# Rescheduling the overlap of the next batch's adapter layer with the current batch's MLP: stage offsets, transpose evacuation, residual and bias placement

A Trainium2 kernel in raw Bass, reviewed for correctness before it was run.

## The reference

~~~python
import numpy as np
import jax
import jax.numpy as jnp
def _softmax(x, axis=-1):
    return jax.nn.softmax(x, axis=axis)
def _gelu(x):
    return jax.nn.gelu(x, approximate=True)
def _silu(x):
    return jax.nn.silu(x)
def _sigmoid(x):
    return jax.nn.sigmoid(x)
def _layernorm(x, axis=-1, eps=1e-05):
    m = jnp.mean(x, axis=axis, keepdims=True)
    v = jnp.var(x, axis=axis, keepdims=True)
    return (x - m) / jnp.sqrt(v + eps)
def _scatter_add(tgt, idx, src, axis=0):
    return tgt.at[idx].add(src)
def _segment_sum(src, seg, n):
    return jax.ops.segment_sum(src, seg, n)
kernel_name = 'mk_cond_resid_d2_seqx_r2_c74ad0'
def setup_inputs(seed: int=0):
    np.random.seed(seed)
    _w = jnp.asarray
    def _rec_inputs():
        import jax
        import jax.numpy as jnp
        _rk = jax.random.key(seed)
        x = -7.109e-05 + 0.9999 * jax.random.normal(jax.random.fold_in(_rk, 1), (16, 512, 512), jnp.float32)
        _lenS = 512 - jax.random.randint(jax.random.fold_in(_rk, 7), (16,), 0, max(1, 512 // 4) + 1, jnp.int32)
        _lenS2 = 512 - jax.random.randint(jax.random.fold_in(_rk, 8), (16,), 0, max(1, 512 // 4) + 1, jnp.int32)
        itok_B_0_8 = jax.random.randint(jax.random.fold_in(_rk, 11), (16,), 0, 9, jnp.int32)
        itok_B_0_7 = jax.random.randint(jax.random.fold_in(_rk, 12), (16,), 0, 8, jnp.int32)
        return (x, itok_B_0_8, itok_B_0_7)
    x, itok_B_0_8, itok_B_0_7 = _rec_inputs()
    def _L0_cond_setup():
        import jax, jax.numpy as jnp
        import numpy as np
        LN_EPS = 1e-05
        key = jax.random.key(seed)
        ks = jax.random.split(key, 8)
        B, S, H, A, L = (32, 1024, 512, 128, 10)
        return {'hidden_states': jax.random.normal(ks[0], (B, S, H), dtype=jnp.float32), 'language_ids': jax.random.randint(ks[1], (B,), 0, L, dtype=jnp.int64), 'W1': jax.random.normal(ks[2], (L, H, A), dtype=jnp.float32) * (1.0 / np.sqrt(H)), 'b1': jnp.zeros((L, A), dtype=jnp.float32), 'W2': jax.random.normal(ks[3], (L, A, H), dtype=jnp.float32) * (1.0 / np.sqrt(A)), 'b2': jnp.zeros((L, H), dtype=jnp.float32), 'gamma': jnp.ones((L, H), dtype=jnp.float32), 'beta': jnp.zeros((L, H), dtype=jnp.float32)}
    _L0_cond_all = _L0_cond_setup()
    _L0_cond_in = {k: v for k, v in _L0_cond_all.items() if k in ('W1', 'b1', 'W2', 'b2', 'gamma', 'beta')}
    del _L0_cond_all
    def _L1_cond_setup():
        import jax, jax.numpy as jnp
        import numpy as np
        IN, HID, OUT, PART, E = (512, 2048, 512, 128, 8)
        B, N = (16, 1024)
        key = jax.random.key(seed)
        ks = jax.random.split(key, 8)
        s1 = 1.0 / np.sqrt(IN)
        s2 = 1.0 / np.sqrt(HID)
        return {'x': jax.random.normal(ks[0], (B, N, IN), dtype=jnp.float32), 'indices': jax.random.randint(ks[1], (B,), 0, E, dtype=jnp.int64), 'W1': jax.random.uniform(ks[2], (IN, HID), jnp.float32, -s1, s1), 'b1': jax.random.uniform(ks[3], (HID,), jnp.float32, -s1, s1), 'W2': jax.random.uniform(ks[4], (HID, OUT - PART), jnp.float32, -s2, s2), 'b2': jax.random.uniform(ks[5], (OUT - PART,), jnp.float32, -s2, s2), 'We': jax.random.uniform(ks[6], (E, HID, PART), jnp.float32, -s2, s2), 'be': jax.random.uniform(ks[7], (E, PART), jnp.float32, -s2, s2)}
    _L1_cond_all = _L1_cond_setup()
    _L1_cond_in = {k: v for k, v in _L1_cond_all.items() if k in ('W1', 'b1', 'W2', 'b2', 'We', 'be')}
    del _L1_cond_all
    return {'x': x, 'itok_B_0_8': itok_B_0_8, 'itok_B_0_7': itok_B_0_7, 'L0_cond_W1': _L0_cond_in['W1'], 'L0_cond_b1': _L0_cond_in['b1'], 'L0_cond_W2': _L0_cond_in['W2'], 'L0_cond_b2': _L0_cond_in['b2'], 'L0_cond_gamma': _L0_cond_in['gamma'], 'L0_cond_beta': _L0_cond_in['beta'], 'L1_cond_W1': _L1_cond_in['W1'], 'L1_cond_b1': _L1_cond_in['b1'], 'L1_cond_W2': _L1_cond_in['W2'], 'L1_cond_b2': _L1_cond_in['b2'], 'L1_cond_We': _L1_cond_in['We'], 'L1_cond_be': _L1_cond_in['be']}
def reference(x, itok_B_0_8, itok_B_0_7, L0_cond_W1, L0_cond_b1, L0_cond_W2, L0_cond_b2, L0_cond_gamma, L0_cond_beta, L1_cond_W1, L1_cond_b1, L1_cond_W2, L1_cond_b2, L1_cond_We, L1_cond_be):
    import jax
    import jax.numpy as jnp
    def _L0_cond_ref(hidden_states, language_ids, W1, b1, W2, b2, gamma, beta):
        import jax, jax.numpy as jnp
        import numpy as np
        LN_EPS = 1e-05
        w1 = W1[language_ids]
        w2 = W2[language_ids]
        h = jnp.einsum('bsh,bha->bsa', hidden_states, w1) + b1[language_ids][:, None, :]
        h = jax.nn.relu(h)
        adapted = jnp.einsum('bsa,bah->bsh', h, w2) + b2[language_ids][:, None, :]
        x = hidden_states + adapted
        mean = jnp.mean(x, axis=-1, keepdims=True)
        var = jnp.mean(jnp.square(x - mean), axis=-1, keepdims=True)
        normed = (x - mean) * jax.lax.rsqrt(var + LN_EPS)
        return normed * gamma[language_ids][:, None, :] + beta[language_ids][:, None, :]
    def _L1_cond_ref(x, indices, W1, b1, W2, b2, We, be):
        import jax, jax.numpy as jnp
        import numpy as np
        IN, HID, OUT, PART, E = (512, 2048, 512, 128, 8)
        B, N = (16, 1024)
        h = jax.nn.gelu(jnp.einsum('bni,ih->bnh', x, W1) + b1, approximate=False)
        shared_x = jnp.einsum('bnh,ho->bno', h, W2) + b2
        We_sel = We[indices]
        be_sel = be[indices]
        expert_x = jnp.einsum('bnh,bhp->bnp', h, We_sel) + be_sel[:, None, :]
        return jnp.concatenate([shared_x, expert_x], axis=-1)
    x = x + _L0_cond_ref(x, itok_B_0_8, L0_cond_W1, L0_cond_b1, L0_cond_W2, L0_cond_b2, L0_cond_gamma, L0_cond_beta)
    x = x + _L1_cond_ref(x, itok_B_0_7, L1_cond_W1, L1_cond_b1, L1_cond_W2, L1_cond_b2, L1_cond_We, L1_cond_be)
    return x
_drawn_inputs = setup_inputs
def setup_inputs(seed=0):
    import zlib
    import numpy as np
    out = dict(_drawn_inputs(seed))
    spreads = {'L0_cond_b1': (0.0, 0.1),
     'L0_cond_b2': (0.0, 0.1),
     'L0_cond_gamma': (1.0, 0.2),
     'L0_cond_beta': (0.0, 0.1)}
    factors = {'L1_cond_b1': 8.0, 'L1_cond_b2': 8.0, 'L1_cond_be': 8.0}
    for name, (base, spread) in spreads.items():
        noise = np.random.default_rng([zlib.crc32(name.encode()), seed]).standard_normal(out[name].shape)
        drawn = base * np.exp(spread * noise) if base else spread * noise
        out[name] = jnp.asarray(drawn.astype(out[name].dtype))
    for name, factor in factors.items():
        out[name] = (out[name] * factor).astype(out[name].dtype)
    return out
~~~

## The kernel before

This version passed the check below.

~~~python
import numpy as np
import concourse.bass as bass
from concourse import mybir
P = 128
class Batch:
    def __init__(self, reg, offset):
        self.reg, self.offset = reg, offset
    def index(self):
        return self.reg + self.offset
    def count(self, per_batch, extra):
        return self.reg * per_batch + (self.offset * per_batch + extra)
def build(nc, xT, x, lang, expert, a_w1, a_b1, a_w2, a_b2, a_gamma, a_beta,
          m_w1, m_b1, m_w2, m_b2, m_we, m_be, out):
    f32, f32r, i32 = mybir.dt.float32, mybir.dt.float32r, mybir.dt.int32
    ALU, ACT = mybir.AluOpType, mybir.ActivationFunctionType
    EPS = 1e-5
    BATCHES, TOK, D = x.shape
    HID = m_b1.shape[0] * m_b1.shape[1]
    SHARED, PART = m_w2.shape[1], m_we.shape[-1]
    LANGS, EXPERTS = a_w1.shape[0], m_we.shape[0]
    KC = D // P
    TT = TOK // P
    HC = HID // P
    LAG = 2
    PAIRS = HC // 2
    def sb(name, shape, dt=f32):
        return nc.alloc_sbuf_tensor(name, shape, dt)
    w1_hi, w1_lo = (sb(f"w1_{h}", [P, HC, KC, P], f32r) for h in ("hi", "lo"))
    w2_hi, w2_lo = (sb(f"w2_{h}", [P, HC, D], f32r) for h in ("hi", "lo"))
    x1T_hi, x1T_lo = (sb(f"x1T_{h}", [P, KC, TOK], f32r) for h in ("hi", "lo"))
    g_raw = sb("g_raw", [P, 2, TOK])
    g_hi, g_lo = (sb(f"g_{h}", [P, 2, TOK], f32r) for h in ("hi", "lo"))
    x1 = sb("x1", [P, TT, D])
    resid = sb("resid", [P, TT, D])
    expert_raw = sb("expert_raw", [P, 2, 2, PART])
    m_bias = sb("m_bias", [P, D])
    m_b1_sb = sb("m_b1_sb", [P, HC])
    xT_raw = sb("xT_raw", [P, 2, TOK])
    xT_hi, xT_lo = (sb(f"xT_{h}", [P, 2, TOK], f32r) for h in ("hi", "lo"))
    x_sb = sb("x_sb", [P, TT, D])
    u = sb("u", [P, 2, D])
    a_w_raw = sb("a_w_raw", [P, 2, D])
    aw1_hi, aw1_lo = (sb(f"aw1_{h}", [P, KC, P], f32r) for h in ("hi", "lo"))
    aw2_hi, aw2_lo = (sb(f"aw2_{h}", [P, D], f32r) for h in ("hi", "lo"))
    h0_raw = xT_raw[:, 0, :]
    h0_hi, h0_lo = (sb(f"h0_{h}", [P, TOK], f32r) for h in ("hi", "lo"))
    b2_bc, gamma_bc, beta_bc = (sb(n, [P, D]) for n in ("b2_bc", "gamma_bc", "beta_bc"))
    a_b1_sb = sb("a_b1_sb", [P, 1])
    stats = sb("stats", [P, 6])
    mean_var = sb("mean_var", [P, 2, 2])
    var_eps = sb("var_eps", [P, 2])
    rstd = sb("rstd", [P, 2])
    spare = sb("spare", [P, 1])
    ones = sb("ones", [P, 1, 1])
    minus_half = sb("minus_half", [P, 1])
    ident = sb("ident", [P, P])
    w_raw = resid
    up = [nc.alloc_psum_tensor(f"up{n}", [P, TOK], f32) for n in range(2)]
    down = [nc.alloc_psum_tensor(f"down{t}", [P, D], f32) for t in range(TT)]
    aux = [nc.alloc_psum_tensor(f"aux{n}", [P, TOK], f32) for n in range(2)]
    def sem(name):
        return nc.alloc_semaphore(name)
    in_xT = [sem(f"in_xT{n}") for n in range(2)]
    in_x = [sem(f"in_x{t}") for t in range(TT)]
    in_aw = [sem(f"in_aw{n}") for n in range(2)]
    in_vec, in_b1, in_mb, in_const = sem("in_vec"), sem("in_b1"), sem("in_mb"), sem("in_const")
    in_e = [sem(f"in_e{n}") for n in range(2)]
    in_w = [sem(f"in_w{n}") for n in range(4)]
    out_done = [sem(f"out_done{t}") for t in range(TT)]
    pe_up, pe_down, pe_y = sem("pe_up"), sem("pe_down"), sem("pe_y")
    pe_a1, pe_a2, pe_tr = sem("pe_a1"), sem("pe_a2"), sem("pe_tr")
    act_g, act_ghi, act_xhi = sem("act_g"), sem("act_ghi"), sem("act_xhi")
    act_h0, act_h0hi, act_x1hi = sem("act_h0"), sem("act_h0hi"), sem("act_x1hi")
    dve_glo, dve_xlo, dve_h0lo, dve_x1lo = sem("dve_glo"), sem("dve_xlo"), sem("dve_h0lo"), sem("dve_x1lo")
    dve_u, dve_st, dve_mv, dve_var, dve_nrm, dve_out = (
        sem(n) for n in ("dve_u", "dve_st", "dve_mv", "dve_var", "dve_nrm", "dve_out"))
    pool_c, pool_ident, pool_aw, pool_awh = sem("pool_c"), sem("pool_ident"), sem("pool_aw"), sem("pool_awh")
    pool_xb, pool_rstd, pool_gm, pool_x1, pool_res = (
        sem(n) for n in ("pool_xb", "pool_rstd", "pool_gm", "pool_x1", "pool_res"))
    pool_eh, pool_e = sem("pool_eh"), sem("pool_e")
    act_whi, dve_w = sem("act_whi"), sem("dve_w")
    def raw(ap):
        return ap.bitcast(f32)
    def three_passes(eng, bank, a_hi, a_lo, b_hi, b_lo, first, last):
        eng.matmul(bank, a_hi, b_hi, start=first, stop=False)
        eng.matmul(bank, a_hi, b_lo, start=False, stop=False)
        return eng.matmul(bank, a_lo, b_hi, start=False, stop=last)
    def pe_up_step(eng, i, j):
        if j >= 2:
            eng.wait_ge(act_g, i.count(HC, j - 1))
        eng.wait_ge(dve_w, 2 * j + 1)
        for k in range(KC):
            if j == 0:
                eng.wait_ge(dve_x1lo, i.count(KC, k + 1))
            last = three_passes(eng, up[j % 2][:, :], w1_hi[:, j, k, :], w1_lo[:, j, k, :],
                                x1T_hi[:, k, :], x1T_lo[:, k, :], k == 0, k == KC - 1)
        last.then_inc(pe_up, 1)
    def pe_down_step(eng, i, j):
        if j == 0:
            eng.wait_ge(dve_out, i.count(TT, 0))
        eng.wait_ge(dve_w, 2 * j + 2)
        if j % 2 == 0:
            eng.wait_ge(pool_e, i.count(PAIRS, j // 2 + 1))
        eng.wait_ge(dve_glo, i.count(HC, j + 1))
        for t in range(TT):
            s = slice(t * P, (t + 1) * P)
            last = three_passes(eng, down[t][:, :], g_hi[:, j % 2, s], g_lo[:, j % 2, s],
                                w2_hi[:, j, :], w2_lo[:, j, :], j == 0, j == HC - 1)
            if j == HC - 1:
                last.then_inc(pe_y, 1)
            elif t == TT - 1:
                last.then_inc(pe_down, 1)
    def pe_adapter_up(eng, m, k):
        if k == 0:
            eng.wait_ge(pool_aw, m.count(2, 1))
        eng.wait_ge(dve_xlo, m.count(KC, k + 1))
        three_passes(eng, aux[0][:, :], aw1_hi[:, k, :], aw1_lo[:, k, :], xT_hi[:, k % 2, :],
                     xT_lo[:, k % 2, :], k == 0, k == KC - 1).then_inc(pe_a1, 1)
    def pe_adapter_down(eng, m, t):
        if t == 0:
            eng.wait_ge(pool_aw, m.count(2, 2))
            eng.wait_ge(dve_h0lo, m.count(1, 1))
        if t >= 2:
            eng.wait_ge(dve_u, m.count(TT, t - 1))
        s = slice(t * P, (t + 1) * P)
        three_passes(eng, aux[(t + 1) % 2][:, :], h0_hi[:, s], h0_lo[:, s],
                     aw2_hi[:, :], aw2_lo[:, :], True, True).then_inc(pe_a2, 1)
    def pe_transpose(eng, m, c):
        if c == 0:
            eng.wait_ge(pool_x1, m.count(TT, TT))
        if c >= 2:
            eng.wait_ge(dve_x1lo, m.count(KC, c - 1))
        for t in range(TT):
            last = eng.transpose(aux[(c + 1) % 2][:, t * P:(t + 1) * P],
                                 x1[:, t, c * P:(c + 1) * P], ident[:, :])
        last.then_inc(pe_tr, 1)
    def act_gelu(eng, i, j):
        eng.wait_ge(pe_up, i.count(HC, j + 1))
        eng.wait_ge(dve_glo, i.count(HC, max(j - 1, 0)))
        eng.activation(g_raw[:, j % 2, :], up[j % 2][:, :], ACT.Gelu,
                       bias=m_b1_sb[:, j:j + 1]).then_inc(act_g, 1)
    def act_gelu_hi(eng, i, j):
        eng.wait_ge(act_g, i.count(HC, j + 1))
        if j >= 2:
            eng.wait_ge(pe_down, i.count(HC - 1, j - 1))
        else:
            eng.wait_ge(pe_y, i.count(TT, 0))
        eng.copy(g_hi[:, j % 2, :], g_raw[:, j % 2, :]).then_inc(act_ghi, 1)
    def weight_tiles(j, n):
        slot = (2 * j + n) % 4
        if n == 0:
            return (w_raw[:, slot, :],
                    *(w[:, j, :, :].rearrange("p k n -> p (k n)") for w in (w1_hi, w1_lo)))
        return (w_raw[:, slot, 0:SHARED], w2_hi[:, j, 0:SHARED], w2_lo[:, j, 0:SHARED])
    def act_weights_hi(eng, j):
        for n in range(2):
            src, hi, _ = weight_tiles(j, n)
            eng.wait_ge(in_w[(2 * j + n) % 4], 16 * ((2 * j + n) // 4 + 1))
            eng.copy(hi, src).then_inc(act_whi, 1)
    def act_xT_hi(eng, m, k):
        eng.wait_ge(in_xT[k % 2], m.count(16 * KC // 2, 16 * (k // 2 + 1)))
        eng.wait_ge(pe_a1, m.count(KC, max(k - 1, 0)))
        eng.copy(xT_hi[:, k % 2, :], xT_raw[:, k % 2, :]).then_inc(act_xhi, 1)
    def act_relu(eng, m):
        eng.wait_ge(pe_a1, m.count(KC, KC))
        eng.wait_ge(dve_xlo, m.count(KC, KC))
        eng.wait_ge(in_b1, m.count(16, 16))
        eng.activation(h0_raw, aux[0][:, :], ACT.Relu, bias=a_b1_sb[:, 0:1]).then_inc(act_h0, 1)
        eng.wait_ge(act_h0, m.count(1, 1))
        eng.wait_ge(pe_a2, m.count(TT, 0))
        eng.copy(h0_hi[:, :], h0_raw).then_inc(act_h0hi, 1)
    def act_x1T_hi(eng, m, c):
        eng.wait_ge(pe_tr, m.count(KC, c + 1))
        eng.wait_ge(pe_up, m.count(HC, 0))
        eng.copy(x1T_hi[:, c, :], aux[(c + 1) % 2][:, :]).then_inc(act_x1hi, 1)
    def dve_gelu_lo(eng, i, j):
        eng.wait_ge(act_ghi, i.count(HC, j + 1))
        eng.tensor_tensor(g_lo[:, j % 2, :], g_raw[:, j % 2, :], raw(g_hi[:, j % 2, :]),
                          ALU.subtract).then_inc(dve_glo, 1)
    def dve_weights_lo(eng, j):
        for n in range(2):
            src, hi, lo = weight_tiles(j, n)
            eng.wait_ge(act_whi, 2 * j + n + 1)
            eng.tensor_tensor(lo, src, raw(hi), ALU.subtract).then_inc(dve_w, 1)
    def dve_xT_lo(eng, m, k):
        eng.wait_ge(act_xhi, m.count(KC, k + 1))
        eng.tensor_tensor(xT_lo[:, k % 2, :], xT_raw[:, k % 2, :], raw(xT_hi[:, k % 2, :]),
                          ALU.subtract).then_inc(dve_xlo, 1)
    def dve_relu_lo(eng, m):
        eng.wait_ge(act_h0hi, m.count(1, 1))
        eng.tensor_tensor(h0_lo[:, :], h0_raw, raw(h0_hi[:, :]), ALU.subtract).then_inc(dve_h0lo, 1)
    def dve_x1T_lo(eng, m, c):
        eng.wait_ge(act_x1hi, m.count(KC, c + 1))
        eng.tensor_tensor(x1T_lo[:, c, :], aux[(c + 1) % 2][:, :], raw(x1T_hi[:, c, :]),
                          ALU.subtract).then_inc(dve_x1lo, 1)
    def dve_moments(eng, m, t):
        s = t % 2
        eng.wait_ge(pe_a2, m.count(TT, t + 1))
        eng.wait_ge(pool_xb, m.count(2 * TT, 2 * t + 1))
        eng.tensor_tensor(u[:, s, :], aux[(t + 1) % 2][:, :], u[:, s, :], ALU.add).then_inc(dve_u, 1)
        eng.wait_ge(dve_u, m.count(TT, t + 1))
        eng.bn_stats(stats[:, :], u[:, s, :]).then_inc(dve_st, 1)
        eng.wait_ge(dve_st, m.count(TT, t + 1))
        eng.memset(spare[:, :], 0.0)
        eng.bn_aggr(mean_var[:, s, :], stats[:, :]).then_inc(dve_mv, 1)
        eng.wait_ge(dve_mv, m.count(TT, t + 1))
        eng.tensor_scalar(var_eps[:, s:s + 1], mean_var[:, s, 1:2], EPS, None, ALU.add).then_inc(dve_var, 1)
    def dve_normalise(eng, m, t):
        s = t % 2
        eng.wait_ge(pool_rstd, m.count(TT, t + 1))
        eng.tensor_scalar(u[:, s, :], u[:, s, :], mean_var[:, s, 0:1], rstd[:, s:s + 1],
                          ALU.subtract, ALU.mult).then_inc(dve_nrm, 1)
    def dve_output(eng, i, t):
        eng.wait_ge(pe_y, i.count(TT, t + 1))
        eng.wait_ge(pool_res, i.count(TT, t + 1))
        eng.tensor_tensor(resid[:, t, :], down[t][:, :], resid[:, t, :], ALU.add).then_inc(dve_out, 1)
    def pool_adapter_weights(eng, m, n):
        hi, lo = ((aw1_hi[:, :, :].rearrange("p k n -> p (k n)"), aw1_lo[:, :, :].rearrange("p k n -> p (k n)"))
                  if n == 0 else (aw2_hi[:, :], aw2_lo[:, :]))
        eng.wait_ge(in_aw[n], m.count(16, 16))
        eng.wait_ge(pe_a1 if n == 0 else pe_a2, m.count(KC if n == 0 else TT, 0))
        eng.tensor_tensor(hi, a_w_raw[:, n, :], ones[:, 0, :].to_broadcast([P, D]), ALU.mult).then_inc(pool_awh, 1)
        eng.wait_ge(pool_awh, m.count(2, n + 1))
        eng.tensor_tensor(lo, a_w_raw[:, n, :], raw(hi), ALU.subtract).then_inc(pool_aw, 1)
    def pool_bias(eng, m, t):
        s = t % 2
        eng.wait_ge(in_x[t], m.count(16, 16))
        if t == 0:
            eng.wait_ge(in_vec, m.count(48, 48))
        eng.wait_ge(pool_x1, m.count(TT, max(t - 1, 0)))
        eng.tensor_tensor(u[:, s, :], x_sb[:, t, :], b2_bc[:, :], ALU.add).then_inc(pool_xb, 1)
        eng.wait_ge(pool_xb, m.count(2 * TT, 2 * t + 1))
        eng.tensor_tensor(x_sb[:, t, :], x_sb[:, t, :], beta_bc[:, :], ALU.add).then_inc(pool_xb, 1)
    def pool_rsqrt(eng, m, t):
        s = t % 2
        eng.wait_ge(dve_var, m.count(TT, t + 1))
        eng.wait_ge(dve_nrm, m.count(TT, max(t - 1, 0)))
        eng.tensor_tensor(rstd[:, s:s + 1], var_eps[:, s:s + 1], minus_half[:, :], ALU.pow).then_inc(pool_rstd, 1)
    def pool_finish(eng, m, t, has_last):
        s = t % 2
        eng.wait_ge(dve_nrm, m.count(TT, t + 1))
        eng.tensor_tensor(u[:, s, :], u[:, s, :], gamma_bc[:, :], ALU.mult).then_inc(pool_gm, 1)
        eng.wait_ge(pool_gm, m.count(TT, t + 1))
        eng.wait_ge(pool_xb, m.count(2 * TT, 2 * t + 2))
        if has_last:
            eng.wait_ge(pool_res, m.count(TT, 0))
        eng.wait_ge(pe_tr, m.count(KC, 0))
        eng.tensor_tensor(x1[:, t, :], u[:, s, :], x_sb[:, t, :], ALU.add).then_inc(pool_x1, 1)
    def pool_residual(eng, i, t):
        eng.wait_ge(pool_x1, i.count(TT, TT))
        eng.wait_ge(in_mb, i.count(16, 32))
        eng.wait_ge(out_done[t], i.count(16, 0))
        eng.tensor_tensor(resid[:, t, :], x1[:, t, :], m_bias[:, :], ALU.add).then_inc(pool_res, 1)
    def pool_expert(eng, m, p, has_last):
        js, cols = slice(2 * p, 2 * p + 2), slice(SHARED, D)
        eng.wait_ge(in_e[p % 2], m.count(16 * PAIRS // 2, 16 * (p // 2 + 1)))
        if has_last:
            last = Batch(m.reg, m.offset - 1)
            if p < PAIRS - 1:
                eng.wait_ge(pe_down, last.count(HC - 1, 2 * p + 2))
            else:
                eng.wait_ge(pe_y, last.count(TT, TT))
        eng.tensor_tensor(w2_hi[:, js, cols], expert_raw[:, p % 2, :, :], ones[:, :, :].to_broadcast([P, 2, PART]), ALU.mult).then_inc(pool_eh, 1)
        eng.wait_ge(pool_eh, m.count(PAIRS, p + 1))
        eng.tensor_tensor(w2_lo[:, js, cols], expert_raw[:, p % 2, :, :], raw(w2_hi[:, js, cols]),
                          ALU.subtract).then_inc(pool_e, 1)
    def load_xT(eng, m, k):
        if k < 2:
            eng.wait_ge(dve_xlo, m.count(KC, 0))
            if k == 0:
                eng.wait_ge(dve_h0lo, m.count(1, 0))
        else:
            eng.wait_ge(dve_xlo, m.count(KC, k - 1))
        eng.dma_start(xT_raw[:, k % 2, :], xT[m.index(), k, :, :]).then_inc(in_xT[k % 2], 16)
    def load_layer0(eng, m, language):
        eng.wait_ge(pool_aw, m.count(2, 0))
        eng.dma_start(a_w_raw[:, 0, :], a_w1[language, :, :]).then_inc(in_aw[0], 16)
        eng.dma_start(a_w_raw[:, 1, :], a_w2[language, :, :]).then_inc(in_aw[1], 16)
        eng.wait_ge(act_h0, m.count(1, 0))
        eng.dma_start(a_b1_sb[:, :], a_b1[language, :, :]).then_inc(in_b1, 16)
        eng.wait_ge(pool_x1, m.count(TT, 0))
        for dst, src in ((b2_bc, a_b2), (gamma_bc, a_gamma), (beta_bc, a_beta)):
            eng.dma_start(dst[:, :], src[language, :, :].to_broadcast([P, D])).then_inc(in_vec, 16)
        for t in range(TT):
            eng.dma_start(x_sb[:, t, :], x[m.index(), t * P:(t + 1) * P, :]).then_inc(in_x[t], 16)
    def load_weights(eng, chunks):
        for j in chunks:
            for n in range(2):
                v = 2 * j + n
                if v >= 4:
                    eng.wait_ge(dve_w, v - 3)
                src = m_w1[j, :, :] if n == 0 else m_w2[j * P:(j + 1) * P, :]
                eng.dma_start(w_raw[:, v % 4, 0:src.shape[-1]], src).then_inc(in_w[v % 4], 16)
    def load_expert(eng, m, expert_id, p):
        eng.wait_ge(pool_e, m.count(PAIRS, max(p - 1, 0)))
        eng.dma_start(expert_raw[:, p % 2, :, :], m_we[expert_id, p, :, :, :]).then_inc(in_e[p % 2], 16)
    def load_expert_bias(eng, m, expert_id):
        eng.wait_ge(pool_res, m.count(TT, 0))
        eng.dma_start(m_bias[:, SHARED:D], m_be[expert_id, :, :].to_broadcast([P, PART])).then_inc(in_mb, 16)
    def store(eng, i, t):
        eng.wait_ge(dve_out, i.count(TT, t + 1))
        eng.dma_start(out[i.index(), t * P:(t + 1) * P, :], resid[:, t, :]).then_inc(out_done[t], 16)
    def ids(eng, m):
        language = eng.value_load(lang[0:1, bass.ds(m.index(), 1)], min_val=0, max_val=LANGS - 1)
        expert_id = eng.value_load(expert[0:1, bass.ds(m.index(), 1)], min_val=0, max_val=EXPERTS - 1)
        return language, expert_id
    first = Batch(0, 0)
    EARLY = 6
    def weights_at(j):
        return [w for w in (EARLY + 2 * j, EARLY + 2 * j + 1) if w < HC]
    XT, A1, RELU, A2, LN = 1, 2, 6, 7, 8
    def pe_iteration(eng, i, m):
        for j in range(HC):
            pe_up_step(eng, i, j)
            if m:
                if A1 <= j < A1 + KC:
                    pe_adapter_up(eng, m, j - A1)
                if A2 <= j < A2 + TT:
                    pe_adapter_down(eng, m, j - A2)
                if j >= HC - 2:
                    pe_transpose(eng, m, j - (HC - 2))
            if j >= LAG:
                pe_down_step(eng, i, j - LAG)
        pe_down_step_order = range(HC - LAG, HC)
        for j in pe_down_step_order:
            if m and j == HC - LAG:
                pe_transpose(eng, m, 2)
            if m and j == HC - LAG + 1:
                pe_transpose(eng, m, 3)
            pe_down_step(eng, i, j)
    def act_iteration(eng, i, m):
        for j in range(HC):
            act_gelu(eng, i, j)
            if i is first:
                for w in weights_at(j):
                    act_weights_hi(eng, w)
            if m and XT <= j < XT + KC:
                act_xT_hi(eng, m, j - XT)
            if m and j == RELU:
                act_relu(eng, m)
            act_gelu_hi(eng, i, j)
        if m:
            for c in range(KC):
                act_x1T_hi(eng, m, c)
    def dve_iteration(eng, i, m):
        for j in range(HC):
            if i is first:
                for w in weights_at(j):
                    dve_weights_lo(eng, w)
            if m:
                if XT <= j < XT + KC:
                    dve_xT_lo(eng, m, j - XT)
                if j == RELU:
                    dve_relu_lo(eng, m)
                if LN < j <= LN + TT:
                    dve_normalise(eng, m, j - LN - 1)
                if LN <= j < LN + TT:
                    dve_moments(eng, m, j - LN)
            dve_gelu_lo(eng, i, j)
        if m:
            for c in range(KC):
                dve_x1T_lo(eng, m, c)
        for t in range(TT):
            dve_output(eng, i, t)
    def pool_iteration(eng, i, m):
        if i is not first:
            for t in range(TT):
                pool_residual(eng, i, t)
        if not m:
            return
        for j in range(HC):
            if j < 2:
                pool_adapter_weights(eng, m, j)
            if j in (2, 3):
                pool_bias(eng, m, j - 2)
            if i is first and j == LN:
                eng.wait_ge(dve_w, 2 * HC)
                for t in range(TT):
                    pool_residual(eng, i, t)
            if LN < j <= LN + TT:
                t = j - LN - 1
                pool_finish(eng, m, t, True)
                if t + 2 < TT:
                    pool_bias(eng, m, t + 2)
            if LN <= j < LN + TT:
                pool_rsqrt(eng, m, j - LN)
            if j >= 4 and j % 2 == 0:
                pool_expert(eng, m, (j - 4) // 2, True)
        for p in range((HC - 4) // 2, PAIRS):
            pool_expert(eng, m, p, True)
    def sp_iteration(eng, i, m):
        if m:
            language, expert_id = ids(eng, m)
            load_xT(eng, m, 0)
            load_xT(eng, m, 1)
            load_layer0(eng, m, language)
            if i is first:
                load_weights(eng, weights_at(0) + weights_at(1) + weights_at(2))
            load_xT(eng, m, 2)
            if i is first:
                load_weights(eng, weights_at(3))
            load_xT(eng, m, 3)
            if i is first:
                load_weights(eng, weights_at(4) + weights_at(5) + weights_at(6))
            load_expert(eng, m, expert_id, 0)
            load_expert(eng, m, expert_id, 1)
            load_expert_bias(eng, m, expert_id)
            for p in range(2, PAIRS):
                load_expert(eng, m, expert_id, p)
        for t in range(TT):
            store(eng, i, t)
    def run(eng, iteration):
        iteration(eng, first, Batch(0, 1))
        with eng.Fori(1, BATCHES - 1) as reg:
            iteration(eng, Batch(reg, 0), Batch(reg, 1))
        iteration(eng, Batch(0, BATCHES - 1), None)
    block_ctx = nc.Block()
    with block_ctx as block:
        @block.sync
        def _(eng):
            language, expert_id = ids(eng, first)
            load_xT(eng, first, 0)
            load_xT(eng, first, 1)
            load_layer0(eng, first, language)
            load_xT(eng, first, 2)
            load_xT(eng, first, 3)
            load_weights(eng, range(EARLY))
            eng.dma_start(m_b1_sb[:, :], m_b1).then_inc(in_const, 16)
            eng.dma_start(m_bias[:, 0:SHARED], m_b2.to_broadcast([P, SHARED])).then_inc(in_mb, 16)
            load_expert_bias(eng, first, expert_id)
            for p in range(PAIRS):
                load_expert(eng, first, expert_id, p)
            run(eng, sp_iteration)
            for t in range(TT):
                eng.wait_ge(out_done[t], 16 * BATCHES)
        @block.tensor
        def _(eng):
            for k in range(KC):
                pe_adapter_up(eng, first, k)
            for t in range(TT):
                pe_adapter_down(eng, first, t)
            eng.wait_ge(pool_ident, 1)
            for c in range(KC):
                pe_transpose(eng, first, c)
            run(eng, pe_iteration)
        @block.scalar
        def _(eng):
            for k in range(KC):
                act_xT_hi(eng, first, k)
            act_relu(eng, first)
            for j in range(EARLY):
                act_weights_hi(eng, j)
            for c in range(KC):
                act_x1T_hi(eng, first, c)
            eng.wait_ge(in_const, 16)
            run(eng, act_iteration)
        @block.vector
        def _(eng):
            for k in range(KC):
                dve_xT_lo(eng, first, k)
            dve_relu_lo(eng, first)
            for t in range(TT + 1):
                if t > 0:
                    dve_normalise(eng, first, t - 1)
                if t < TT:
                    dve_moments(eng, first, t)
                dve_weights_lo(eng, t)
            for j in range(TT + 1, EARLY):
                dve_weights_lo(eng, j)
            for c in range(KC):
                dve_x1T_lo(eng, first, c)
            run(eng, dve_iteration)
        @block.gpsimd
        def _(eng):
            eng.memset(minus_half[:, :], -0.5).then_inc(pool_c, 1)
            eng.memset(ident[:, :], 0.0).then_inc(pool_c, 1)
            eng.memset(ones[:, :, :], 1.0).then_inc(pool_c, 1)
            eng.wait_ge(pool_c, 3)
            eng.affine_select(out=ident[:, :], in_=ident[:, :], compare_op=ALU.not_equal, fill=1.0,
                              base=0, pattern=[[-1, P]], channel_multiplier=1).then_inc(pool_ident, 1)
            pool_adapter_weights(eng, first, 0)
            pool_adapter_weights(eng, first, 1)
            pool_bias(eng, first, 0)
            pool_bias(eng, first, 1)
            for t in range(TT + 1):
                if t > 0:
                    pool_finish(eng, first, t - 1, False)
                    if t + 1 < TT:
                        pool_bias(eng, first, t + 1)
                if t < TT:
                    pool_rsqrt(eng, first, t)
            for p in range(PAIRS):
                pool_expert(eng, first, p, False)
            run(eng, pool_iteration)
def kernel(x, itok_B_0_8, itok_B_0_7, L0_cond_W1, L0_cond_b1, L0_cond_W2, L0_cond_b2,
           L0_cond_gamma, L0_cond_beta, L1_cond_W1, L1_cond_b1, L1_cond_W2, L1_cond_b2,
           L1_cond_We, L1_cond_be):
    import concourse.bacc as bacc
    from concourse.bass_utils import run_bass_kernel_spmd
    B, S, D = x.shape
    L, _, A = L0_cond_W1.shape
    HID = L1_cond_W1.shape[1]
    E, _, PART = L1_cond_We.shape
    KC, HC = D // P, HID // P
    c = np.ascontiguousarray
    arrays = {
        "xT": c(np.asarray(x).transpose(0, 2, 1).reshape(B, KC, P, S)),
        "x": c(x),
        "lang": c(np.asarray(itok_B_0_8).reshape(1, B)),
        "expert": c(np.asarray(itok_B_0_7).reshape(1, B)),
        "a_w1": c(np.asarray(L0_cond_W1).reshape(L, KC, P, A).transpose(0, 2, 1, 3).reshape(L, P, KC * A)),
        "a_b1": c(np.asarray(L0_cond_b1).reshape(L, A, 1)),
        "a_w2": c(L0_cond_W2),
        "a_b2": c(np.asarray(L0_cond_b2).reshape(L, 1, D)),
        "a_gamma": c(np.asarray(L0_cond_gamma).reshape(L, 1, D)),
        "a_beta": c(np.asarray(L0_cond_beta).reshape(L, 1, D)),
        "m_w1": c(np.asarray(L1_cond_W1).reshape(KC, P, HC, P).transpose(2, 1, 0, 3).reshape(HC, P, KC * P)),
        "m_b1": c(np.asarray(L1_cond_b1).reshape(HC, P).T),
        "m_w2": c(L1_cond_W2),
        "m_b2": c(np.asarray(L1_cond_b2).reshape(1, D - PART)),
        "m_we": c(np.asarray(L1_cond_We).reshape(E, HC // 2, 2, P, PART).transpose(0, 1, 3, 2, 4)),
        "m_be": c(np.asarray(L1_cond_be).reshape(E, 1, PART)),
    }
    nc = bacc.Bacc("TRN2", target_bir_lowering=False, num_devices=1, dynamic_dma_scratch_size=256)
    args = [nc.dram_tensor(n, a.shape, mybir.dt.from_np(a.dtype), kind="ExternalInput").ap()
            for n, a in arrays.items()]
    out = nc.dram_tensor("out", (B, S, D), mybir.dt.float32, kind="ExternalOutput").ap()
    build(nc, *args, out)
    return run_bass_kernel_spmd(nc, [arrays], core_ids=[0]).results[0]["out"]
~~~

## The change

The kernel overlaps the adapter layer of batch m with the MLP of batch i = m − 1. This change moves the adapter stages one hidden chunk later and evacuates the first two x1 transposes before the last chunk's GELU split, so that the tensor engine can go on to transposes 2 and 3 sooner. On the Pool engine, the next adapter weights are split before the current batch's residual is formed. The residual moves to step 2 and the first two bias additions to steps 4 and 5.

~~~diff
--- before.py
+++ after.py
@@ -307,9 +307,9 @@
     first = Batch(0, 0)
     EARLY = 6
     def weights_at(j):
         return [w for w in (EARLY + 2 * j, EARLY + 2 * j + 1) if w < HC]
-    XT, A1, RELU, A2, LN = 1, 2, 6, 7, 8
+    XT, A1, RELU, A2, LN = 2, 3, 7, 8, 9
     def pe_iteration(eng, i, m):
         for j in range(HC):
             pe_up_step(eng, i, j)
             if m:
@@ -337,12 +337,15 @@
             if m and XT <= j < XT + KC:
                 act_xT_hi(eng, m, j - XT)
             if m and j == RELU:
                 act_relu(eng, m)
+            if m and j == HC - 1:
+                act_x1T_hi(eng, m, 0)
+                act_x1T_hi(eng, m, 1)
             act_gelu_hi(eng, i, j)
         if m:
-            for c in range(KC):
-                act_x1T_hi(eng, m, c)
+            act_x1T_hi(eng, m, 2)
+            act_x1T_hi(eng, m, 3)
     def dve_iteration(eng, i, m):
         for j in range(HC):
             if i is first:
                 for w in weights_at(j):
@@ -355,25 +358,30 @@
                 if LN < j <= LN + TT:
                     dve_normalise(eng, m, j - LN - 1)
                 if LN <= j < LN + TT:
                     dve_moments(eng, m, j - LN)
+                if j == HC - 1:
+                    dve_x1T_lo(eng, m, 0)
+                    dve_x1T_lo(eng, m, 1)
             dve_gelu_lo(eng, i, j)
         if m:
-            for c in range(KC):
-                dve_x1T_lo(eng, m, c)
+            dve_x1T_lo(eng, m, 2)
+            dve_x1T_lo(eng, m, 3)
         for t in range(TT):
             dve_output(eng, i, t)
     def pool_iteration(eng, i, m):
-        if i is not first:
+        if not m:
             for t in range(TT):
                 pool_residual(eng, i, t)
-        if not m:
             return
         for j in range(HC):
             if j < 2:
                 pool_adapter_weights(eng, m, j)
-            if j in (2, 3):
-                pool_bias(eng, m, j - 2)
+            if j == 2 and i is not first:
+                for t in range(TT):
+                    pool_residual(eng, i, t)
+            if j in (4, 5):
+                pool_bias(eng, m, j - 4)
             if i is first and j == LN:
                 eng.wait_ge(dve_w, 2 * HC)
                 for t in range(TT):
                     pool_residual(eng, i, t)
~~~

## The check

The check is the build for the chip, then a run in the instruction-level simulator with its race detector on. The run must end, and the outputs must be finite and agree with the reference within bounds. The ways it can end:

A. it passes
B. a data race: two accesses to the same memory (SBUF, PSUM or DRAM) that nothing orders, a PSUM bank conflict among them
C. a semaphore race: a wait that different increments can meet, or an increment or clear that is not ordered with a wait and can change what the wait sees
D. deadlock or hang: instructions wait on each other for ever, whether the build finds the cycle, the simulator stops, or the run times out
E. NaN or inf turns up in an output or on the way
F. wrong values: finite, but they differ from the reference by more than the check allows
G. a read of memory that was never written or still holds another tile's data, or an access out of bounds
H. the build refuses the kernel: no space, an operand or instruction that the hardware rules do not allow, or a check of the builder such as low-precision accumulation
I. the chip stops the program with an error

## The review, before the run

Constants: KC = TT = 4, HC = 16, PAIRS = 8. Every engine runs in program order, so moving a stage is safe only if no wait now precedes, on its own engine, the work that feeds it.

**x1 transposes (aux banks, x1T).** At j = 15 Scalar runs GELU 15, then `act_x1T_hi` 0 and 1, then `act_gelu_hi`. They need `pe_tr` 1 and 2 and all 16 `pe_up`. The tensor engine reaches transposes 0 and 1 at j = 14 and 15 without needing GELU-hi 15. Transpose 2 waits for `dve_x1lo` count 1, which now comes earlier. Safe.

**Transpose 0 against LN = 9.** It waits for four `pool_x1` at PE j = 14. Normalise 3 sits at DVE j = 13 and needs only down steps up to 10. Safe.

**xT, ReLU, adapter down.** xT_hi 2 at j = 4 needs adapter-up 0 at PE j = 3. ReLU at j = 7 needs adapter-up 3 at PE j = 6. Adapter-down 0 at PE j = 8 needs `dve_h0lo` from DVE j = 7. `h0_raw` aliases `xT_raw` slot 0 and is guarded by the `dve_xlo` wait. Safe.

**First-trip weight loads.** SP's xT 2 waits for DVE j = 2, which needs chunks 10 and 11, already queued. xT 3 waits for DVE j = 3, which needs chunks 12 and 13, queued just before it. Safe.

**Residual on later trips.** It runs at Pool j = 2, before `pool_finish` overwrites x1 and before any wait on experts 2 to 7. The adapter-weight waits before it depend on loads that stand ahead of the bias load in SP's order. The last trip forms its residual and returns. Safe.

**Residual on the first trip: the least trusted place.** It is still tied to LN by `if i is first and j == LN:`, so it moves from j = 8 to j = 9. Expert loading is not tied to LN: `if j >= 4 and j % 2 == 0` runs `pool_expert` 0, 1 and 2 at j = 4, 6 and 8.

In the old order, j = 8 ran the residual first and expert 2 at the end of the same step. In the new order, expert 2 at j = 8 precedes the residual at j = 9.

SP issues `load_expert` 0, `load_expert` 1, `load_expert_bias`, then `load_expert` 2 to 7. The bias load begins with `eng.wait_ge(pool_res, m.count(TT, 0))`. With m = Batch(0, 1) that is `pool_res` ≥ 4. The prologue forms no residual, so the count is 0 until Pool j = 9.

Pool's expert 2 waits for `in_e[0]` ≥ `m.count(64, 32)` = 96. The prologue gives 64 (p = 0, 2, 4, 6) and expert 0 of batch 1 gives 80. The last 16 come from `load_expert` 2, which sits behind SP's bias wait.

So Pool at j = 8 waits for SP's load, and SP waits for the residual at Pool j = 9. No other engine increments either semaphore, so this is a closed cycle.

The rest then stalls. `pool_rsqrt` 0 at Pool j = 9 never runs, so DVE stops at normalise 0 (j = 10). Moments 1 follows it, so `dve_u` stays at 5, and adapter-down 3 at PE j = 11 waits for 6. Scalar runs dry soon after. Output 0 is never stored.

**Races before the stall.** `u`, `x_sb`, `w_raw`/`resid` and the PSUM banks keep their earlier waits, including `eng.wait_ge(dve_w, 2 * HC)` before the first residual overwrites the aliased weight staging. None is missing.

**Shapes, dtypes, numerics.** No operand or arithmetic changes.

A 3%, B 2%, C 1%, D 91%, E 0.5%, F 1%, G 0.5%, H 0.5%, I 0.5%.

Forecast: D.

## The result

The version deadlocked.

~~~text
DeadlockException: Deadlock detected!
simulate(): machine quiescent with 13 timeline(s) still parked — deadlock:
  core 0 I-2366: parked on SemWait { wait: SyncWait { sync_type: semaphore, id: 123, ant_name: Some("pe_down"), wait_mode: sem_ge_imm, wait_value: Some(10), wait_reg: None }, receive_overhead_ns: 8 }
  core 0 I-2368: parked on DeviceAcquire { device: Engine { engine: Activation, component: WAIT_STAGE }, role: OTHER, parts: DeviceParts { mask: 65535, mode: 0 } }
  core 0 I-2892: parked on SemWait { wait: SyncWait { sync_type: semaphore, id: 149, ant_name: Some("pool_rstd"), wait_mode: sem_ge_imm, wait_value: Some(5), wait_reg: None }, receive_overhead_ns: 7 }
  core 0 I-2894: parked on DeviceAcquire { device: Engine { engine: DVE, component: WAIT_STAGE }, role: OTHER, parts: DeviceParts { mask: 65535, mode: 0 } }
  core 0 I-3326: parked on SemWait { wait: SyncWait { sync_type: semaphore, id: 112, ant_name: Some("in_e0"), wait_mode: sem_ge_imm, wait_value: Some(96), wait_reg: None }, receive_overhead_ns: 8 }
  core 0 I-3679: parked on SemWait { wait: SyncWait { sync_type: semaphore, id: 152, ant_name: Some("pool_res"), wait_mode: sem_ge_imm, wait_value: Some(4), wait_reg: None }, receive_overhead_ns: 0 }
  core 0 I-944: parked on DeviceAcquire { device: Engine { engine: PE, component: WAIT_STAGE }, role: OTHER, parts: DeviceParts { mask: 65535, mode: 0 } }
  core 0 I-944: parked on SemWait { wait: SyncWait { sync_type: semaphore, id: 138, ant_name: Some("dve_u"), wait_mode: sem_ge_imm, wait_value: Some(6), wait_reg: None }, receive_overhead_ns: 29 }
  core 0 I-945: parked on DeviceAcquire { device: Engine { engine: PE, component: WAIT_STAGE }, role: OTHER, parts: DeviceParts { mask: 65535, mode: 0 } }
  core 0 I-946: parked on DeviceAcquire { device: Engine { engine: PE, component: WAIT_STAGE }, role: OTHER, parts: DeviceParts { mask: 65535, mode: 0 } }
  core 0 I-948: parked on DeviceAcquire { device: Engine { engine: PE, component: WAIT_STAGE }, role: OTHER, parts: DeviceParts { mask: 65535, mode: 0 } }
  Core 0: PL waits for SP, SP waits for PL.
  The program has branches, so an instruction said to be still to come may never run.
  Core 0: PL is stuck at I-3326 (EventSemaphore, just before kernel.py:263): in_e0 (Sem112) is 80 and must be >= 96. SP I-307 (DMACopy, kernel.py:296) would add 16, but comes 3 instructions after I-3679, where SP is stuck; 6 more instructions would add to it.
[cut]
~~~

## The repair

A later version passed the same check. Against the failing version:

~~~diff
--- before.py
+++ after.py
@@ -412,9 +412,9 @@
                 load_weights(eng, weights_at(4) + weights_at(5) + weights_at(6))
             load_expert(eng, m, expert_id, 0)
             load_expert(eng, m, expert_id, 1)
-            load_expert_bias(eng, m, expert_id)
             for p in range(2, PAIRS):
                 load_expert(eng, m, expert_id, p)
+            load_expert_bias(eng, m, expert_id)
         for t in range(TT):
             store(eng, i, t)
     def run(eng, iteration):
~~~

## Why

The fault lies in two lines of the Pool program that are tied to different step numbers, and in the order of the loads on SP.

On the first trip i = Batch(0, 0) and m = Batch(0, 1). The line `if i is first and j == LN:` places the residual. The line `if j >= 4 and j % 2 == 0:` places `pool_expert` 0, 1, 2 at fixed steps j = 4, 6, 8. The change set `XT, A1, RELU, A2, LN = 2, 3, 7, 8, 9`, so LN went from 8 to 9. With LN = 8 the residual stood earlier in step 8 than the expert line. With LN = 9 it comes one step after expert 2.

**Pool order:** expert 2 (j = 8), then the residual and after it `pool_rsqrt` 0 (both j = 9).

**SP order:** `load_expert` 0, `load_expert` 1, `load_expert_bias`, then `load_expert` 2.

- Expert 2 on Pool waits for `in_e[0]` ≥ 64 + 32 = 96. The prologue's pairs 0, 2, 4 and 6 give 64, and pair 0 of batch 1 gives 80. The next 16 come from `load_expert` 2, which stands behind the bias load on SP.
- The bias load on SP begins with `eng.wait_ge(pool_res, m.count(TT, 0))`, which is 4. The prologue forms no residual. The four increments stand behind expert 2 on Pool.

Each engine's waiter therefore stands in front of what the other needs. The tool shows this: `in_e0 (Sem112) is 80 and must be >= 96`, SP parked on `pool_res` at 4, and "PL waits for SP, SP waits for PL."

The other engines are consequences.

- DVE waits for `pool_rstd` ≥ 5. That is normalise 0 of batch 1, at j = 10.
- The tensor engine waits for `dve_u` ≥ 6. That is adapter-down 3, at j = 11, since moments 1 never ran.
- Scalar waits for `pe_down` ≥ 10. That is `act_gelu_hi` 11. Down step 9 would bring the count to 10, but it follows adapter-down 3 on the tensor engine.

**The repair** moves one call, `load_expert_bias(eng, m, expert_id)`, behind the loop that issues `load_expert` 2 to 7. It removes no wait; it cures the cycle because `load_expert` 2 no longer stands behind the wait on `pool_res`. Between `load_expert` 1 and 2, SP now waits for `pool_e` ≥ 9, which expert 0 at j = 4 supplies.

`load_expert` 7 waits for `pool_e` ≥ 14, which is expert 5 at j = 14. By then the residual of j = 9 is done, and the bias wait is already met. The protection of `m_bias` stays: the load still waits for the residuals that read the old value. The next residual waits for `in_mb` ≥ 48, which this load completes.

The repaired version keeps the new constants, the split of the x1 transposes' evacuation, the moved `pool_bias` calls and the later-trip residual at j = 2, and it passes. So none of these, LN = 9 included, fails the check once the bias load stands behind `load_expert` 7. On later trips the residual at j = 2 precedes expert 2, so by the code this cycle exists on the first trip only. The failing run never got past that trip.

Another small change would be to write `j == 8` in place of `j == LN` in the Pool residual, restoring the old order (not run). The output after "[cut]" is not known. The named cycle does not need it.

## On a chip

Yes by the code, though it was not run on a chip: two in-order engine programs wait on semaphores that only the other's later instructions can raise far enough. The Trainium skill, "Debugging Trainium Hangs", lists an unsatisfiable set of semaphore waits as a cause of hangs, and describes the execute ending in a timeout (`NRT_TIMEOUT`, or status 1204).

## The review in hindsight

The review was right in cause and letter. The deciding step was to ask which Pool work is tied to LN and which is not: "Expert loading is not tied to LN". It then compared expert 2 at j = 8 with the residual at j = 9, and read SP's order of loads for the wait between `load_expert` 1 and 2.

Its numbers match the run: `in_e[0]` at 80 against 96, `pool_res` ≥ 4, the wait for `dve_u` ≥ 6 (its value of 5 is not printed), and DVE at normalise 0. It left the Scalar engine vague ("Scalar runs dry soon after"). The exact place, `act_gelu_hi` 11 waiting for `pe_down` ≥ 10, can be counted from the same lines.

Its "safe" findings on the moved evacuation, the adapter stages and the later-trip residual agree with the repaired version, which keeps all of them and passes.

## What to carry to other kernels

When a schedule constant moves, list every stage on each engine that is tied to it and every stage tied to a literal step number, and look for pairs whose order has flipped. For each flipped pair, read the queue of the engine that loads for them: a wait placed ahead of unrelated loads makes those loads depend on it too. Check the special first trip on its own, since its order can differ from that of the loop's trips.
